# A change to a kernel

A Trainium2 kernel in Tile for eight cores. Each change is traced through the code before it is run; then its result is given, and at the end why.

## The inputs

From the reference program:

~~~python
kernel_name = 'mk_macaron_d1_jaxref_r4_5c4b86'
~~~

The reference program's inputs, by name, type and shape, before any split over the cores:

~~~text
L0_attn_x: bfloat16 [2, 2048, 256]
L0_attn_W_dq: bfloat16 [256, 64]
L0_attn_W_uq: bfloat16 [64, 256]
L0_attn_W_dkv: bfloat16 [256, 64]
L0_attn_W_uk: bfloat16 [64, 256]
L0_attn_W_uv: bfloat16 [64, 256]
L0_attn_W_o: bfloat16 [256, 256]
L0_ffn_wqkv: bfloat16 [2, 256, 1536]
L0_ffn_q_scale: bfloat16 [2, 64]
L0_ffn_k_scale: bfloat16 [2, 64]
L0_ffn_wo: bfloat16 [2, 512, 256]
L0_ffn_ln_g: bfloat16 [2, 256]
L0_ffn_ln_b: bfloat16 [2, 256]
L0_ffn_w1: bfloat16 [2, 256, 1364]
L0_ffn_b1: bfloat16 [2, 1364]
L0_ffn_w2: bfloat16 [2, 682, 256]
L0_ffn_b2: bfloat16 [2, 256]
~~~

## The kernel

This version passes the check below. Parts that the changes do not touch are left out, as marked.

~~~python
import ml_dtypes
import numpy as np
import concourse.bass as bass
from concourse import mybir
A = mybir.ActivationFunctionType
O = mybir.AluOpType
X = mybir.AxisListType.X
F16 = mybir.dt.float16
F32 = mybir.dt.float32
BF = mybir.dt.bfloat16
GROUP = [list(range(8))]
T = 512
HALO = 128
# ... lines 14 to 22 left out
def _tables():
# ... lines 24 to 26 left out
    pos = np.arange(-HALO, T, dtype=np.float64)
    ang = pos[None] * inv[:, None]
    sc = base[:, None] ** ((pos[None] - 192) / 64)
    cq, sq = 8.0 * np.cos(ang) * sc, 8.0 * np.sin(ang) * sc
    ck, sk = np.cos(ang) / sc, np.sin(ang) / sc
    rep = lambda t: np.tile(t, (4, 1))
    rope = np.stack([rep(cq), rep(sq), rep(ck), rep(sk)], 1).astype(np.float32)
    eye = np.eye(128)
    kk, qq = np.arange(128)[:, None], np.arange(128)[None]
    tri = np.where(kk <= qq, 0.0, NEG)
# ... lines 37 to 39 left out
    mats = np.concatenate([m.astype(np.float64) for m in (eye, eye - 1 / 256, -np.ones((128, 128)) / 256, np.ones((128, 128)) / 256, blk, -eye / MSC, tri.T, tri, kbias)], 1)
    return rope.astype(np.float16), mats.astype(ml_dtypes.bfloat16)
class Net:
    def __init__(self, tc, ins, outs, P, PS):
        self.tc, self.nc, self.ins, self.outs, self.P, self.PS = tc, tc.nc, ins, outs, P, PS
    def big(self, dt=F32, shape=None):
        return self.PS.tile(shape or [128, 2, 512], dt, name="big", tag="big", bufs=self.nbig)
    def one(self, dt=F32, shape=None):
        return self.PS.tile(shape or [128, 512], dt, name="one", tag="one", bufs=self.none)
    def tmp(self, shape, dt, tag, bufs=2):
        return self.P.tile(shape, dt, name=tag, tag=tag, bufs=bufs)
    def keep(self, shape, dt, name):
        return self.P.tile(shape, dt, name=name, tag=name, bufs=1)
    def after(self, inst, prev, why):
        self.tc.add_manual_dep(inst.ins, prev.ins.name, mybir.DependencyInfo(mybir.DependencyClass.NoSync, mybir.DependencyReason.DATA), reason=why)
    def setup(self):
        nc, ins, keep = self.nc, self.ins, self.keep
        rope, mats = _tables()
        nc.scalar.preload_act_table_set("natural_log_exp_and_others")
        xin = keep([128, 4, 256], BF, "xin")
        nc.sync.dma_start(out=xin[:], in_=ins["L0_attn_x"].rearrange("a (t p) d -> p (a t) d", p=128))
        self.xin = xin
        matb = keep([128, 1025], BF, "matb")
# ... lines 63 to 65 left out
        self.eyeb, self.cen, self.mcen, self.var1, self.blk, self.meye = [mat(i) for i in range(6)]
        self.triq, self.trik = mat(6), mat(7)
        self.tri2 = matb[:, None, 768:1024].rearrange("p a (b c) -> p a b c", b=2).to_broadcast([128, 2, 2, 128])
        self.raw, self.wqkv, self.wqk = [], [], []
        wsrc = [ins["L0_ffn_wqkv"][l].rearrange("(k p) f -> p k f", p=128) for l in range(2)]
        self.raw = [self.tmp([128, 2, 1024], BF, "raw", 2) for l in range(2)]
        self.wqkv = [keep([128, 2, 512], BF, f"wv{l}") for l in range(2)]
        nc.sync.dma_start(out=self.raw[0][:], in_=wsrc[0][:, :, 0:1024])
        rows = keep([48, 128], BF, "rows")
        nc.gpsimd.memset(rows[:], 0.0)
        for n, r in (("L0_ffn_q_scale", 0), ("L0_ffn_k_scale", 4)):
            nc.gpsimd.dma_start(out=rows[r:r + 4, :].rearrange("r (j d) -> r j d", j=4), in_=ins[n].rearrange("l (h d) -> (l h) d", h=2)[:, None, :].to_broadcast([4, 4, 32]))
        for n, r in (("L0_ffn_ln_g", 8), ("L0_ffn_ln_b", 12), ("L0_ffn_b2", 16)):
            nc.gpsimd.dma_start(out=rows[r:r + 4, :], in_=ins[n].rearrange("l (k p) -> (l k) p", p=128))
        b1d = ins["L0_ffn_b1"]
        for l in range(2):
            for g in range(2):
                nc.gpsimd.dma_start(out=rows[20 + 11 * l + 5 * g:25 + 11 * l + 5 * g, :], in_=b1d[l, 682 * g:682 * g + 640].rearrange("(c p) -> c p", p=128))
            nc.gpsimd.dma_start(out=rows[30 + 11 * l:31 + 11 * l, :].rearrange("r (g f) -> r g f", g=2)[:, :, 0:42], in_=b1d[l:l + 1, :].rearrange("l (g f) -> l g f", g=2)[:, :, 640:682])
        ropef = keep([128, 4, HALO + T], F16, "ropef")
        rope_d = nc.inline_tensor(rope)
        nc.scalar.dma_start(out=ropef[:], in_=rope_d[:, :, :])
        self.ropef = ropef
        cst = keep([128, 4], F32, "cst")
        flag_d = nc.inline_tensor(np.tile(np.array([0, 1, 1, 1, 0, 1, 1, 1], np.float32)[:, None], (1, 128)))
        pid = nc.scalar.partition_id()
        nc.scalar.dma_start(out=cst[:, 3:4], in_=flag_d[bass.ds(pid, 1), :].rearrange("a p -> p a"))
        nc.vector.memset(cst[:, 1:2], 1e-5)
        nc.vector.memset(cst[:, 2:3], 1e-30)
        self.kbias, self.eps, self.tiny, self.flag = cst[:, 0:1], cst[:, 1:2], cst[:, 2:3], cst[:, 3:4]
        nc.scalar.dma_start(out=self.wqkv[0][:], in_=wsrc[0][:, :, 1024:1536])
# ... lines 97 to 103 stand in the diff
        eye16 = keep([128, 128], F16, "eye16")
        nc.vector.tensor_copy(eye16[:], self.eyeb)
        self.eye16 = eye16[:]
        nc.vector.tensor_copy(cst[:, 0:1], matb[:, 1024:1025])
        self.x16 = keep([128, 2, 1 + HALO + T], F16, "x16")
# ... lines 109 to 116 stand in the diff
        self.hT = keep([128, 6, T], F16, "hT")
        nc.gpsimd.memset(self.hT[:, 5, :], 0.0)
        self.load_x()
        self.cols = keep([128, 48], F32, "cols")
        self.colb = keep([128, 48], BF, "colb")
        tp = self.one(BF, [128, 48])
        nc.tensor.transpose(tp[:], rows[:], self.eyeb[0:48, 0:48])
        nc.vector.tensor_copy(self.cols[:], tp[:])
        nc.vector.tensor_copy(self.colb[:], tp[:])
        self.b2 = lambda l, k: self.cols[:, 16 + 2 * l + k:17 + 2 * l + k]
        self.prep_qk(0)
    def prep_qk(self, l):
        nc, keep = self.nc, self.keep
        wp = keep([128, 2, 2, 2, 2, 128], BF, f"wqk{l}")
# ... lines 131 to 145 stand in the diff
        eng.dma_start(out=self.w1b[l][:], in_=ins["L0_ffn_w1"][l].rearrange("(k p) f -> p k f", p=128))
        eng.dma_start(out=self.wo[l][:], in_=ins["L0_ffn_wo"][l].rearrange("(k p) f -> p k f", p=128))
        nc.gpsimd.memset(self.w2[l][:, 5, :], 0.0)
        eng.dma_start(out=self.w2[l][:, 0:5, :], in_=ins["L0_ffn_w2"][l, 0:640].rearrange("(k p) f -> p k f", p=128))
        eng.dma_start(out=self.w2[l][0:42, 5, :], in_=ins["L0_ffn_w2"][l, 640:682])
    def prep_ff(self, l):
        nc, keep, w1b = self.nc, self.keep, self.w1b[l]
        w1 = keep([128, 2, 11, 128], F16, f"w1s{l}")
        w1p = keep([128, 2, 128], BF, f"w1p{l}")
        nc.gpsimd.memset(w1p[:], 0.0)
        for g in range(2):
            nc.gpsimd.tensor_copy(w1p[:, :, 64 * g:64 * g + 42], w1b[:, :, 682 * g + 640:682 * g + 682])
        for k in range(2):
            lg = self.cols[:, 8 + 2 * l + k:9 + 2 * l + k]
            nc.vector.tensor_scalar(w1[:, k, 0:10, :].rearrange("p (g c) f -> p g (c f)", g=2), w1b[:, k, :].rearrange("p (g f) -> p g f", g=2)[:, :, 0:640], lg, None, op0=O.mult)
            nc.vector.tensor_scalar(w1[:, k, 10, :], w1p[:, k, :], lg, None, op0=O.mult)
        pb = self.one()
        for c in range(11):
            for k in range(2):
                if c < 10:
                    o = 128 * c if c < 5 else 682 + 128 * (c - 5)
                    lh = w1b[:, k, o:o + 128]
                else:
                    lh = w1p[:, k, :]
                nc.tensor.matmul(pb[:, c:c + 1], lh, self.colb[:, 12 + 2 * l + k:13 + 2 * l + k], start=(k == 0), stop=(k == 1))
        b1 = keep([128, 11], F32, f"b1{l}")
        nc.vector.tensor_tensor(b1[:], pb[:, 0:11], self.cols[:, 20 + 11 * l:31 + 11 * l], op=O.add)
        self.w1[l], self.b1[l] = w1, b1
    def load_mla(self):
        nc, ins, keep = self.nc, self.ins, self.keep
        wd = keep([128, 2, 128], BF, "wd")
        nc.sync.dma_start(out=wd[:, :, 0:64], in_=ins["L0_attn_W_dq"].rearrange("(k p) f -> p k f", p=128))
        nc.sync.dma_start(out=wd[:, :, 64:128], in_=ins["L0_attn_W_dkv"].rearrange("(k p) f -> p k f", p=128))
        wu = keep([128, 2, 64], BF, "wu")
        wuv = keep([128, 2, 32], BF, "wuv")
        nc.gpsimd.memset(wu[:], 0.0)
        nc.gpsimd.memset(wuv[:], 0.0)
        for h in range(2):
            nc.sync.dma_start(out=wu[0:64, h, 32 * h:32 * h + 16], in_=ins["L0_attn_W_uq"][:, 16 * h:16 * h + 16])
        nc.sync.dma_start(out=wu[64:128, 0, :].rearrange("p (h d) -> p h d", h=2)[:, :, 0:16], in_=ins["L0_attn_W_uk"].rearrange("p (h d) -> p h d", h=2))
        nc.sync.dma_start(out=wuv[64:128, :, 0:16], in_=ins["L0_attn_W_uv"].rearrange("p (h d) -> p h d", h=2))
        nc.gpsimd.tensor_scalar(wu[0:64], wu[0:64], 0.25, None, op0=O.mult)
        woA = keep([128, 2, 256], BF, "woA")
        nc.sync.dma_start(out=woA[:], in_=ins["L0_attn_W_o"].rearrange("(k p) f -> p k f", p=128))
# ... lines 190 to 213 stand in the diff
        nc.gpsimd.tensor_copy(send[:], self.x16[:, :, T:T + 129])
        ev = self.tmp([128, 8, 2, 129], F16, "hev", 1)
        with tc.collective(replica_groups=GROUP, shared_outs=[ev[:]], sems=1) as cc:
            (recv,) = cc.sems
            cc.remote_dma_broadcast_einops(ev[:], send[:], remote_sem=recv, repeat="R p k f -> S p R k f")
            cc.wait_inc(recv, 16, acquire=[ev[:]])
        slot = (nc.vector.partition_id() + 7) % 8
        nc.vector.tensor_scalar(self.x16[:, :, 0:129], ev[:, bass.ds(slot, 1), :, :].rearrange("p a k f -> p (a k) f"), self.flag, None, op0=O.mult)
    def col_exchange(self):
        nc, tc = self.nc, self.tc
        send = self.tmp([128, 2], F16, "csend")
        nc.vector.tensor_copy(send[:, 0:1], self.xm16[:, 1, T:T + 1])
        nc.vector.tensor_copy(send[:, 1:2], self.xm16[:, 1, T:T + 1])
        ev = self.tmp([128, 8, 2], F16, "cev")
        with tc.collective(replica_groups=GROUP, shared_outs=[ev[:]], sems=1) as cc:
            (recv,) = cc.sems
            cc.remote_dma_broadcast_einops(ev[:], send[:], remote_sem=recv, repeat="R p f -> S p R f")
# ... lines 231 to 239 stand in the diff
        for h in range(2):
            nc.tensor.matmul(ss[:], self.blk, sq[:, h, :], start=(h == 0), stop=(h == 1))
        rn = self.tmp([128, w], F32, "rs")
# ... lines 243 to 327 stand in the diff
        for k in range(2):
            nc.tensor.matmul(ps[:], self.xcols(k, 128 * (t - 1), 128), self.wqkv[l][:, k, :], start=(k == 0), stop=(k == 1))
        nc.scalar.activation(self.vA[:, t, :, 0:64], ps[:].rearrange("p (h d) -> p h d", h=8), A.Copy)
    def attend(self, i0):
# ... lines 332 to 353 stand in the diff
            for h in range(8):
                pr = probs[h // 2]
                ov = o[:, h // 4, 65 * (h % 4):65 * (h % 4) + 65]
                for kt in range(2):
                    nc.tensor.matmul(ov, pr[:, 2 * (h % 2) + qi, kt, :], self.vA[:, i0 + qi + kt, h, :], start=(kt == 0), stop=(kt == 1))
            rl = self.tmp([128, 2, 4], F32, "rl")
            og = o[:, :, 0:260].rearrange("p b (h d) -> p b h d", h=4)
            nc.vector.reciprocal(rl[:], og[:, :, :, 64])
            ot = self.tmp([128, 2, 4, 64], F16, "o16")
            nc.vector.tensor_tensor(ot[:], og[:, :, :, 0:64], rl[:, :, :, None].to_broadcast([128, 2, 4, 64]), op=O.mult)
            tp = self.one(F16, [128, 4, 128])
            for k in range(4):
                nc.tensor.transpose(tp[:, k, :], ot[:].rearrange("p b h d -> p (b h d)")[:, 128 * k:128 * k + 128], self.eye16)
            i = i0 + qi
            nc.vector.tensor_copy(self.oT[:, :, 128 * i:128 * i + 128], tp[:])
    def own16(self):
# ... lines 370 to 391 stand in the diff
        c16 = self.keep([128, T], F16, "c16")
        nc.scalar.activation(c16[:], cp[:], A.Copy)
        call = self.tmp([128, 8, T], F16, "wide", 1)
        with tc.collective(replica_groups=GROUP, shared_outs=[call[:]], sems=1) as cc:
            (recv,) = cc.sems
            cc.remote_dma_broadcast_einops(call[:], c16[:], remote_sem=recv, repeat="R p f -> S p R f")
            cc.wait_inc(recv, 16, acquire=[call[:]])
        self.QT = QT = [self.tmp([128, 2048], F16, "QT0", 1), self.tmp([128, 2048], F16, "oT", 1)]
        self.KT = KT = self.keep([128, 2048], F16, "KT")
        self.VT = VT = self.keep([128, 2, 16, 64], BF, "VT")
        wuv = self.wuv[:].rearrange("p h d -> p (h d)")
        for qb in range(4):
            sl = slice(512 * qb, 512 * qb + 512)
            qs = self.big()
            ks = self.one()
            for b in range(2):
                nc.tensor.matmul(ks[64 * b:64 * b + 64, :], self.wu[64:128, 0, :], call[64:128, 4 * b + qb, :], start=True, stop=True)
                for h in range(2):
                    nc.tensor.matmul(qs[64 * b:64 * b + 64, h, :], self.wu[0:64, h, :], call[0:64, 4 * b + qb, :], start=True, stop=True)
            nc.scalar.activation(KT[:, sl], ks[:], A.Identity, bias=self.kbias)
            nc.vector.tensor_copy(QT[0][:, sl], qs[:, 0, :])
            nc.scalar.activation(QT[1][:, sl], qs[:, 1, :], A.Copy)
        for b in range(2):
            for hf in range(2):
                pv = self.one()
                for kt in range(8):
                    nc.tensor.matmul(pv[:, 64 * kt:64 * kt + 64], call[64:128, 4 * b + 2 * hf + kt // 4, 128 * (kt % 4):128 * (kt % 4) + 128], wuv[64:128, :], start=True, stop=True)
                nc.vector.tensor_copy(VT[:, b, 8 * hf:8 * hf + 8, :], pv[:].rearrange("p (t d) -> p t d", t=8))
        nc.gpsimd.memset(VT[:].rearrange("p b t (h d) -> p (b t h) d", h=2)[:, :, 16:17], 1.0)
        self.mp = [self.keep([128, 2, 4, 32], BF, f"mp{i}") for i in range(4)]
        for t in self.mp:
# ... lines 423 to 431 stand in the diff
                    for f in lst[len(lst) * i // n:len(lst) * (i + 1) // n]:
                        f()
        orecv = self.keep([128, 4, 256], F16, "orecv")
        od = self.keep([128, 8, 4, 32], F16, "od")
        with tc.collective(replica_groups=GROUP, shared_outs=[od[:]], sems=1) as cc:
            (recv,) = cc.sems
# ... lines 438 to 444 stand in the diff
                nc.tensor.transpose(tp[:, 128 * t:128 * t + 128], orecv[:, t, 128 * k:128 * k + 128], self.eye16)
            nc.scalar.activation(oT[:, k, :], tp[:], A.Copy)
        ps = self.big()
        for m in range(2):
# ... lines 449 to 461 stand in the diff
                for j in range(2):
                    r = slice(64 * j, 64 * j + 64)
                    nc.tensor.matmul(s[:, j, 0:w], QT[g2][r, 128 * i:128 * i + 128], KT[r, 512 * kb:512 * kb + w], start=True, stop=True, skip_group_check=True)
                if kb == nkb - 1:
                    for j in range(2):
                        nc.tensor.matmul(s[:, j, w - 128:w], self.eyeb, self.triq, start=False, stop=True, skip_group_check=True)
                nc.vector.tensor_reduce(mx[:, 2 * g2:2 * g2 + 2, kb:kb + 1], s[:, :, 0:w], axis=X, op=O.max)
            def fold(nkb=nkb, mx=mx, mp=mp):
                for h in range(2):
                    nc.vector.tensor_reduce(mp[:, h, h::2, 16:17], mx[:, 2 * h:2 * h + 2, 0:nkb], axis=X, op=O.max)
            steps += [lambda kb=kb, g2=g2, f=scores: f(kb, g2) for kb in range(nkb) for g2 in range(2)]
            steps.append(fold)
        def augment():
            q = slice(256 * qb, 256 * qb + 256)
            for h in range(2):
# ... lines 477 to 483 stand in the diff
    def mla_out(self, qb):
        nc, QT, KT, VT = self.nc, self.QT, self.KT, self.VT
# ... lines 486 to 504 stand in the diff
                state["ov"] = self.PS.tile([128, 256], F32, name="acc", tag="acc", bufs=1)
            ov = state["ov"]
            pr = state[m, g2]
            for kk in range(2):
                kt = 2 * m + kk
                lo = 0 if m < last or kk == 0 else 128
                for j in range(2):
                    g = 2 * j + g2
                    nc.tensor.matmul(ov[32 * g:32 * g + 32, lo:256], VT[:, j, kt, 32 * g2:32 * g2 + 32], pr[:, j, 256 * kk:256 * kk + 256 - lo], start=(kt == 0), stop=True, skip_group_check=True)
        def finish():
            of = self.tmp([128, 256], F32, "of", 1)
            nc.scalar.activation(of[:], state["ov"][:], A.Copy)
            tp = self.one(shape=[128, 2, 4, 32])
            for t in range(2):
                nc.tensor.transpose(tp[:, t, :, :].rearrange("p g d -> p (g d)"), of[:, 128 * t:128 * t + 128], self.eye32)
            rl = self.tmp([128, 2, 4], F32, "rl2")
            nc.vector.reciprocal(rl[:], tp[:, :, :, 16])
            qb2, t0 = qb // 2, 2 * (qb % 2)
            for b in range(2):
                dst = self.osend[:, 4 * b + qb2, t0:t0 + 2, :].rearrange("p t (h d) -> p t h d", h=2)
                nc.vector.tensor_tensor(dst, tp[:, :, 2 * b:2 * b + 2, 0:16], rl[:, :, 2 * b:2 * b + 2, None].to_broadcast([128, 2, 2, 16]), op=O.mult)
        units = [(m, g2) for m in range(last + 1) for g2 in range(2)]
# ... lines 527 to 533 left out
        steps.append(finish)
        return steps
    def finish(self):
        nc, tc = self.nc, self.tc
        z = self.tmp([128, 2, T], BF, "zb")
        nc.scalar.activation(z[:], self.x32[:], A.Copy)
        zt = self.keep([128, 4, 256], BF, "zt")
        for t in range(4):
            tp = self.one(BF, [128, 256])
            for k in range(2):
                nc.tensor.transpose(tp[:, 128 * k:128 * k + 128], z[:, k, 128 * t:128 * t + 128], self.eyeb)
            nc.vector.tensor_copy(zt[:, t, :], tp[:])
        every = self.tmp([128, 8, 4, 256], BF, "wide", 1)
        with tc.collective(replica_groups=GROUP, shared_outs=[every[:]], sems=1) as cc:
            (recv,) = cc.sems
            cc.remote_dma_broadcast_einops(every[:], zt[:], remote_sem=recv, repeat="R p t f -> S p R t f")
            cc.wait_inc(recv, 16, acquire=[every[:]])
        nc.sync.dma_start(out=self.outs[0].rearrange("a (s t p) d -> p (a s) t d", p=128, t=4), in_=every[:])
    def load_x(self):
        nc = self.nc
        tp = self.big(BF, [128, 2, 512])
        for t in range(4):
            for k in range(2):
                nc.tensor.transpose(tp[:, k, 128 * t:128 * t + 128], self.xin[:, t, 128 * k:128 * k + 128], self.eyeb)
        nc.vector.tensor_copy(self.x32[:], tp[:])
def kernel(tc, ins, outs):
    with tc.sbuf_pool(name="sb", bufs=1) as P:
        n = Net(tc, ins, outs, P, None)
        def stage(name, nbig, none, *fs):
            with tc.psum_pool(name=name, bufs=1) as PS:
# ... lines 564 to 569 stand in the diff
~~~

## The check

Each version is built for the chip and then run in the instruction-level simulator with its race detector on. The run must end, and the outputs must be finite and agree with the reference within bounds. A version can fail by a data race, a semaphore race, a deadlock, NaN or inf, wrong values, a read of memory that it has not written, or a refusal by the build. The simulator fills memory that was never written with NaN and refuses most reads of bytes that still belong to an earlier tile. Tile gives a tile its slot at its first write; tiles of one tag take their slots in the order in which the code first writes them, while other ready work may be reordered; a deadlock over slots is found when the kernel is built. The race detector takes semaphore waits and drains, with what follows from them, as order. Queue order serves between TensorE's matmuls and transposes, except in the row-tile case below; on another engine it does not order a compute instruction's write after an earlier compute instruction's read, whatever the distance. It also counts as data races, when nothing orders them, two engines on one PSUM bank and 32-partition quadrant, reads included; two matmuls from different row tiles of one tiling mode into one bank and quadrant; and two Pool instructions in which different Q7 cores both read or both write the same 16 partitions, the cores being counted from each operand's start partition. A wait on an engine's compute instruction covers its earlier compute instructions. Most reads of SBUF or PSUM bytes last written under another tensor's name are refused, padding included.

## Change 1, to the kernel above

~~~diff
--- before.py
+++ after.py
@@ -97,7 +97,7 @@
         self.wo = [keep([128, 4, 256], BF, f"wo{l}") for l in range(2)]
         self.w2 = [keep([128, 6, 256], BF, f"w2{l}") for l in range(2)]
         self.w1, self.b1, self.w1b = [None, None], [None, None], [None, None]
-        self.wqk, self.tq, self.tk = [None, None], [None, None], [None, None]
+        self.wqk, self.tab, self.tah = [None, None], [None, None], [None, None]
         self.load_ff(0, nc.sync)
         nc.sync.dma_start(out=self.raw[1][:], in_=wsrc[1][:, :, 0:1024])
         nc.scalar.dma_start(out=self.wqkv[1][:], in_=wsrc[1][:, :, 1024:1536])
@@ -109,8 +109,7 @@
         self.xm16 = keep([128, 2, 1 + T], F16, "xm16")
         self.r32 = keep([128, 2, T], F32, "r32")
         self.x32 = keep([128, 2, T], F32, "x32")
-        self.qT = [keep([128, 2, T], F16, f"qT{p}") for p in range(2)]
-        self.kT = [keep([128, 2, HALO + T], F16, f"kT{p}") for p in range(2)]
+        self.QK = [keep([128, 2, 2, HALO + T], F16, f"QK{p}") for p in range(2)]
         self.vA = keep([128, 5, 8, 65], F16, "vA")
         nc.vector.memset(self.vA[:, 1:5, :, 64:65], 1.0)
         nc.vector.tensor_copy(self.vA[:, 0, :, 64:65], self.flag[:, None, :].to_broadcast([128, 8, 1]))
@@ -131,15 +130,16 @@
         for two in range(2):
             nc.vector.tensor_copy(wp[:].rearrange("p k w q t (h d) -> p (k w q) t h d", h=4)[:, :, two, :, :],
                                   self.raw[l][:].rearrange("p k (w h t d) -> p (k w) h t d", w=4, h=4, t=2)[:, :, :, two, :])
-        tq = keep([128, 2, 2, T], F16, f"tq{l}")
-        tk = keep([128, 2, 2, HALO + T], F16, f"tk{l}")
+        eng = nc.vector if l == 0 else nc.gpsimd
+        tab = keep([128, 2, 2, 2, T], F16, f"tab{l}")
+        tah = keep([128, 2, 2, HALO], F16, f"tah{l}")
         for t in range(2):
             for h in range(2):
-                nc.vector.tensor_scalar(tk[:, t, h, :], self.ropef[:, 2 + t, :], self.cols[:, 4 + 2 * l + h:5 + 2 * l + h], None, op0=O.mult)
-        for t in range(2):
-            for h in range(2):
-                nc.vector.tensor_scalar(tq[:, t, h, :], self.ropef[:, t, HALO:], self.cols[:, 2 * l + h:2 * l + h + 1], None, op0=O.mult)
-        self.wqk[l], self.tq[l], self.tk[l] = wp, tq, tk
+                cq, ck = self.cols[:, 2 * l + h:2 * l + h + 1], self.cols[:, 4 + 2 * l + h:5 + 2 * l + h]
+                eng.tensor_scalar(tab[:, t, h, 0, :], self.ropef[:, t, HALO:], cq, None, op0=O.mult)
+                eng.tensor_scalar(tab[:, t, h, 1, :], self.ropef[:, 2 + t, HALO:], ck, None, op0=O.mult)
+                eng.tensor_scalar(tah[:, t, h, :], self.ropef[:, 2 + t, 0:HALO], ck, None, op0=O.mult)
+        self.wqk[l], self.tab[l], self.tah[l] = wp, tab, tah
     def load_ff(self, l, eng):
         nc, ins = self.nc, self.ins
         self.w1b[l] = self.tmp([128, 2, 1364], BF, "w1b", 1)
@@ -190,24 +190,25 @@
         eye32 = keep([128, 128], F32, "eye32")
         nc.gpsimd.tensor_copy(eye32[:], self.eyeb)
         self.wd, self.wu, self.wuv, self.woA, self.eye32 = wd, wu, wuv, woA, eye32[:]
-    def norm(self, src):
-        nc = self.nc
-        xc = self.big()
+    def norm(self, src, w):
+        nc = self.nc
+        xc = self.big() if w == T else self.one(shape=[128, 2, w])
         for k in range(2):
             nc.tensor.matmul(xc[:, k, :], self.cen, src(k), start=True, stop=False)
             nc.tensor.matmul(xc[:, k, :], self.mcen, src(1 - k), start=False, stop=True)
-        sq = self.tmp([128, 2, T], BF, "sq")
+        sq = self.tmp([128, 2, w], BF, "sq")
         nc.scalar.activation(sq[:], xc[:], A.Square)
-        va = self.one()
+        va = self.one(shape=[128, w])
         for k in range(2):
             nc.tensor.matmul(va[:], self.var1, sq[:, k, :], start=(k == 0), stop=(k == 1))
-        rs = self.tmp([128, T], F32, "rs")
+        rs = self.tmp([128, w], F32, "rs")
         nc.scalar.activation(rs[:], va[:], A.Ln, bias=self.eps)
-        nc.scalar.activation(rs[:], rs[:], A.Exp, scale=-0.5)
-        return xc, rs
-    def normed(self, src, out):
-        xc, rs = self.norm(src)
-        self.nc.vector.tensor_tensor(out, xc[:], rs[:, None, :].to_broadcast([128, 2, T]), op=O.mult)
+        last = nc.scalar.activation(rs[:], rs[:], A.Exp, scale=-0.5)
+        return xc, rs, last
+    def normed(self, src, out, w):
+        xc, rs, last = self.norm(src, w)
+        self.nc.vector.tensor_tensor(out, xc[:], rs[:, None, :].to_broadcast([128, 2, w]), op=O.mult)
+        return last
     def halo_exchange(self):
         nc, tc = self.nc, self.tc
         send = self.tmp([128, 2, 129], F16, "hsend")
@@ -231,9 +232,8 @@
             cc.wait_inc(recv, 16, acquire=[ev[:]])
         slot = (nc.vector.partition_id() + 7) % 8
         nc.vector.tensor_scalar(self.xm16[:, 1, 0:1], ev[:, bass.ds(slot, 1), 0:1].rearrange("p a f -> p (a f)"), self.flag, None, op0=O.mult)
-    def rope(self, ps, dst, tab, n, groups):
-        nc = self.nc
-        w = groups * n
+    def rope(self, ps, w, cos, sin, dst):
+        nc = self.nc
         sq = self.tmp([128, 2, w], BF, "sq")
         nc.scalar.activation(sq[:], ps, A.Square)
         ss = self.one(shape=[128, w])
@@ -243,85 +243,115 @@
         nc.scalar.activation(rn[:], ss[:], A.Ln, bias=self.tiny)
         nc.scalar.activation(rn[:], rn[:], A.Exp, scale=-0.5)
         qn = self.tmp([128, 2, w], F16, "qn")
-        for h in range(2):
-            nc.vector.scalar_tensor_tensor(qn[:, h, :], rn[:], 1e12, ps[:, h, :], op0=O.min, op1=O.mult)
+        nc.vector.scalar_tensor_tensor(qn[:], rn[:, None, :].to_broadcast([128, 2, w]), 1e12, ps, op0=O.min, op1=O.mult)
         m1 = self.tmp([128, 2, w], F16, "m1")
         m2 = self.tmp([128, 2, w], F16, "m2")
-        for h in range(2):
-            v = lambda t: t[:, h, :].rearrange("p (g n) -> p g n", g=groups)
-            c = tab[:, 0, h, None, :].to_broadcast([128, groups, n])
-            s = tab[:, 1, h, None, :].to_broadcast([128, groups, n])
-            nc.vector.tensor_tensor(v(m1), v(qn), c, op=O.mult)
-            nc.gpsimd.tensor_tensor(v(m2), v(qn), s, op=O.mult)
-        for g in range(groups):
-            sl = slice(g * n, g * n + n)
-            nc.vector.tensor_tensor(dst(g)[:, 0, :], m1[:, 0, sl], m2[:, 1, sl], op=O.subtract)
-            nc.vector.tensor_tensor(dst(g)[:, 1, :], m1[:, 1, sl], m2[:, 0, sl], op=O.add)
+        v = lambda t: t[:].rearrange("p h (g n) -> p h g n", g=2)
+        nc.vector.tensor_tensor(v(m1), v(qn), cos, op=O.mult)
+        nc.gpsimd.tensor_tensor(v(m2), v(qn), sin, op=O.mult)
+        dst(0, v(m1)[:, 0], v(m2)[:, 1], O.subtract)
+        dst(1, v(m1)[:, 1], v(m2)[:, 0], O.add)
     def qk_w(self, l, which, p, half, k):
         return self.wqk[l][:, k, which, p, half, :]
     def xcols(self, k, lo, n):
         c = 129 + lo - k
         return self.x16[:, k, c:c + n]
-    def layer(self, l):
-        nc = self.nc
-        for p in range(2):
-            for which, dst, tab, off in ((1, self.kT[p], self.tk[l][:, :, :, HALO:], HALO), (0, self.qT[p], self.tq[l], 0)):
-                ps = self.big()
-                for h in range(2):
-                    for k in range(2):
-                        nc.tensor.matmul(ps[:, h, :], self.qk_w(l, which, p, h, k), self.xcols(k, 0, T), start=(k == 0), stop=(k == 1))
-                self.rope(ps, lambda g, dst=dst, off=off: dst[:, :, off:off + T], tab, T, 1)
-        for t in range(1, 5):
-            self.vproj(l, t)
-        ps = self.big(shape=[128, 2, 256])
+    def proj(self, l, p, hf):
+        nc, o = self.nc, 256 * hf
+        ps = self.big()
+        for h in range(2):
+            for qk in range(2):
+                for k in range(2):
+                    nc.tensor.matmul(ps[:, h, 256 * qk:256 * qk + 256], self.qk_w(l, qk, p, h, k), self.xcols(k, o, 256), start=(k == 0), stop=(k == 1))
+        tab = self.tab[l]
+        def dst(h, a, b, op):
+            nc.vector.tensor_tensor(self.QK[p][:, h, :, HALO + o:HALO + o + 256], a, b, op=op)
+        self.rope(ps[:], 512, tab[:, 0, :, :, o:o + 256], tab[:, 1, :, :, o:o + 256], dst)
+    def proj_halo(self, l):
+        nc = self.nc
+        ps = self.one(shape=[128, 2, 256])
         for h in range(2):
             for p in range(2):
                 for k in range(2):
                     nc.tensor.matmul(ps[:, h, 128 * p:128 * p + 128], self.qk_w(l, 1, p, h, k), self.xcols(k, -HALO, HALO), start=(k == 0), stop=(k == 1))
-        self.rope(ps, lambda g: self.kT[g][:, :, 0:HALO], self.tk[l][:, :, :, 0:HALO], HALO, 2)
+        tah = self.tah[l]
+        def dst(h, a, b, op):
+            for p in range(2):
+                nc.vector.tensor_tensor(self.QK[p][:, h, 1, 0:HALO], a[:, p, :], b[:, p, :], op=op)
+        bc = lambda t: tah[:, t, :, None, :].to_broadcast([128, 2, 2, HALO])
+        self.rope(ps[:], 256, bc(0), bc(1), dst)
+    def layer(self, l):
+        nc = self.nc
+        self.oT = self.tmp([128, 4, T], F16, "oT", 1)
+        self.proj_halo(l)
         self.vproj(l, 0)
-        self.oT = self.tmp([128, 4, T], F16, "oT", 1)
-        for i0 in (2, 0):
-            self.attend(i0)
-        if self.w1[l] is None:
-            if l == 1:
-                self.load_ff(1, nc.sync)
-                self.load_mla()
-            self.prep_ff(l)
-            if l == 0:
-                self.prep_qk(1)
-        wo = self.big()
-        for m in range(2):
+        for hf in range(2):
+            for p in range(2):
+                self.proj(l, p, hf)
+            for t in (1, 2):
+                self.vproj(l, 2 * hf + t)
+            self.attend(2 * hf)
+            self.wo_half(l, hf)
+            if hf == 0 and self.w1[l] is None:
+                if l == 1:
+                    self.load_ff(1, nc.sync)
+                    self.load_mla()
+                self.prep_ff(l)
+                if l == 0:
+                    self.prep_qk(1)
+        self.col_exchange()
+        h16, last = [None, None], None
+        for hf in (1, 0):
+            h16[hf] = self.tmp([128, 2, 256], F16, "h16")
+            o = 256 * hf
+            last = self.normed(lambda k: self.xm16[:, k, 1 - k + o:1 - k + o + 256], h16[hf][:], 256)
+        for hf in (1, 0):
+            last = self.feed(l, hf, h16[hf], last)
+            if hf == 0:
+                pre = nc.scalar.preload_act_table_set("natural_log_exp_and_others")
+                self.after(pre, last, "table set after the last gelu")
+            self.feed_out(l, hf)
+            if hf == 1 and l == 0:
+                self.halo_exchange()
+    def wo_half(self, l, hf):
+        nc, sl = self.nc, slice(256 * hf, 256 * hf + 256)
+        wo = self.one(shape=[128, 2, 256])
+        for m in (1, 0):
             for k in range(4):
-                nc.tensor.matmul(wo[:, m, :], self.wo[l][:, k, 128 * m:128 * m + 128], self.oT[:, k, :], start=(k == 0), stop=(k == 3))
-        for m in (1, 0):
-            nc.vector.tensor_tensor(self.r32[:, m, :], wo[:, m, :], self.r32[:, m, :], op=O.add)
-            nc.scalar.activation(self.xm16[:, m, 1:1 + T], self.r32[:, m, :], A.Copy)
-        self.col_exchange()
-        h16 = self.tmp([128, 2, T], F16, "h16")
-        self.normed(lambda k: self.xm16[:, k, 1 - k:1 - k + T], h16[:])
+                nc.tensor.matmul(wo[:, m, :], self.wo[l][:, k, 128 * m:128 * m + 128], self.oT[:, k, sl], start=(k == 0), stop=(k == 3))
+        nc.vector.tensor_tensor(self.r32[:, :, sl], wo[:], self.r32[:, :, sl], op=O.add)
+        nc.scalar.activation(self.xm16[:, :, 1 + 256 * hf:257 + 256 * hf], self.r32[:, :, sl], A.Copy)
+    def feed(self, l, hf, h16, prev):
+        nc, sl, b1 = self.nc, slice(256 * hf, 256 * hf + 256), self.b1[l]
         mm = lambda c, out: [nc.tensor.matmul(out, self.w1[l][:, k, c, :], h16[:, k, :], start=(k == 0), stop=(k == 1)) for k in range(2)]
-        b1 = self.b1[l]
         for c in (10, 0, 1, 2, 3, 4):
-            gg = self.tmp([128, T], F16, "gg", 3)
+            gg = self.tmp([128, 256], F16, "gg", 3)
+            ps = self.one(shape=[128, 2, 256])
             if c == 10:
-                ps = self.one()
-                mm(10, ps[:])
-                nc.scalar.activation(gg[0:42, :], ps[64:106, :], A.Gelu, bias=b1[64:106, 10:11])
-                nc.vector.scalar_tensor_tensor(self.hT[0:42, 5, :], ps[0:42, :], b1[0:42, 10:11], gg[0:42, :], op0=O.add, op1=O.mult)
+                mm(10, ps[:, 0, :])
+                g = nc.scalar.activation(gg[0:42, :], ps[64:106, 0, :], A.Gelu, bias=b1[64:106, 10:11])
+                nc.vector.scalar_tensor_tensor(self.hT[0:42, 5, sl], ps[0:42, 0, :], b1[0:42, 10:11], gg[0:42, :], op0=O.add, op1=O.mult)
+                if prev is not None:
+                    self.after(g, prev, "gelu after the other table set")
             else:
-                ps = self.big()
                 mm(5 + c, ps[:, 1, :])
                 mm(c, ps[:, 0, :])
-                last = nc.scalar.activation(gg[:], ps[:, 1, :], A.Gelu, bias=b1[:, 5 + c:6 + c])
-                nc.vector.scalar_tensor_tensor(self.hT[:, c, :], ps[:, 0, :], b1[:, c:c + 1], gg[:], op0=O.add, op1=O.mult)
-        pre = nc.scalar.preload_act_table_set("natural_log_exp_and_others")
-        self.after(pre, last, "table set after the last gelu")
-        y = self.big()
+                g = nc.scalar.activation(gg[:], ps[:, 1, :], A.Gelu, bias=b1[:, 5 + c:6 + c])
+                nc.vector.scalar_tensor_tensor(self.hT[:, c, sl], ps[:, 0, :], b1[:, c:c + 1], gg[:], op0=O.add, op1=O.mult)
+                if prev is not None:
+                    self.after(g, prev, "gelu after the other table set")
+        return g
+    def feed_out(self, l, hf):
+        nc, sl = self.nc, slice(256 * hf, 256 * hf + 256)
+        y = self.one(shape=[128, 2, 256])
         for m in range(2):
             for k in range(6):
-                nc.tensor.matmul(y[:, m, :], self.w2[l][:, k, 128 * m:128 * m + 128], self.hT[:, k, :], start=(k == 0), stop=(k == 5))
-            nc.vector.scalar_tensor_tensor(self.r32[:, m, :], y[:, m, :], self.b2(l, m), self.r32[:, m, :], op0=O.add, op1=O.add)
+                nc.tensor.matmul(y[:, m, :], self.w2[l][:, k, 128 * m:128 * m + 128], self.hT[:, k, sl], start=(k == 0), stop=(k == 5))
+            nc.vector.scalar_tensor_tensor(self.r32[:, m, sl], y[:, m, :], self.b2(l, m), self.r32[:, m, sl], op0=O.add, op1=O.add)
+        if l == 0:
+            nc.scalar.activation(self.own16()[:, :, sl], self.r32[:, :, sl], A.Copy)
+        else:
+            nc.vector.scalar_tensor_tensor(self.x32[:, :, sl], self.r32[:, :, sl], 0.5, self.x32[:, :, sl], op0=O.mult, op1=O.add)
     def vproj(self, l, t):
         nc = self.nc
         ps = self.one()
@@ -332,22 +362,18 @@
         nc = self.nc
         probs = []
         for p in range(2):
-            ss = [self.big(), self.big()]
             for jj in range(2):
+                s = self.big()
                 for j in range(2):
-                    nc.tensor.matmul(ss[jj][:, j, :].rearrange("p (a b c) -> p a b c", a=2, b=2), self.eyeb, self.tri2, start=True, stop=True, skip_group_check=True)
-            for qi in range(2):
-                for kt in range(2):
-                    c = 256 * qi + 128 * kt
-                    i = i0 + qi
+                    nc.tensor.matmul(s[:, j, :].rearrange("p (a b c) -> p a b c", a=2, b=2), self.eyeb, self.tri2, start=True, stop=True, skip_group_check=True)
+                for kt, i, c, n in ((i0, i0, 0, 128), (i0 + 1, i0, 128, 256), (i0 + 2, i0 + 1, 384, 128)):
                     for h in range(2):
-                        for g in range(4):
-                            r = slice(32 * g, 32 * g + 32)
-                            nc.tensor.matmul(ss[g // 2][:, g % 2, c:c + 128], self.kT[p][r, h, 128 * (i + kt):128 * (i + kt) + 128],
-                                             self.qT[p][r, h, 128 * i:128 * i + 128], start=False, stop=True, skip_group_check=True)
-            for jj in range(2):
+                        for j in range(2):
+                            r = slice(64 * jj + 32 * j, 64 * jj + 32 * j + 32)
+                            nc.tensor.matmul(s[:, j, c:c + n], self.QK[p][r, h, 1, 128 * kt:128 * kt + 128],
+                                             self.QK[p][r, h, 0, HALO + 128 * i:HALO + 128 * i + n], start=False, stop=True, skip_group_check=True)
                 pr = self.tmp([128, 4, 2, 128], BF, "probs", 7)
-                nc.scalar.activation(pr[:].rearrange("p a b c -> p (a b c)"), ss[jj][:].rearrange("p a b -> p (a b)"), A.Exp)
+                nc.scalar.activation(pr[:].rearrange("p a b c -> p (a b c)"), s[:].rearrange("p a b -> p (a b)"), A.Exp)
                 probs.append(pr)
         for qi in range(2):
             o = self.big()
@@ -370,22 +396,23 @@
         return self.x16[:, :, 129:129 + T]
     def ffn(self):
         nc = self.nc
-        t16 = self.tmp([128, 2, T], F16, "h16")
+        t16 = self.tmp([128, 2, T], F16, "t16", 1)
         nc.scalar.activation(t16[:], self.x32[:], A.Copy)
-        xc, rs = self.norm(lambda k: t16[:, k, :])
-        rb = rs[:, None, :].to_broadcast([128, 2, T])
-        nc.vector.tensor_tensor(self.r32[:], xc[:], rb, op=O.mult)
+        for hf in (1, 0):
+            sl = slice(256 * hf, 256 * hf + 256)
+            xc, rs, _ = self.norm(lambda k: t16[:, k, sl], 256)
+            nc.vector.tensor_tensor(self.r32[:, :, sl], xc[:], rs[:, None, :].to_broadcast([128, 2, 256]), op=O.mult)
+            nc.scalar.activation(self.own16()[:, :, sl], self.r32[:, :, sl], A.Copy)
+            if hf == 1:
+                self.halo_exchange()
         for l in range(2):
-            nc.scalar.activation(self.own16(), self.r32[:], A.Copy)
-            self.halo_exchange()
             self.layer(l)
-        nc.vector.scalar_tensor_tensor(self.x32[:], self.r32[:], 0.5, self.x32[:], op0=O.mult, op1=O.add)
     def mla(self):
         nc, tc = self.nc, self.tc
-        x1 = self.tmp([128, 2, T], F16, "h16")
+        x1 = self.tmp([128, 2, T], F16, "t16", 1)
         nc.scalar.activation(x1[:], self.x32[:], A.Copy)
-        y = self.tmp([128, 2, T], F16, "h16")
-        self.normed(lambda k: x1[:, k, :], y[:])
+        y = self.tmp([128, 2, T], F16, "QT0", 1)
+        self.normed(lambda k: x1[:, k, :], y[:], T)
         cp = self.one()
         for k in range(2):
             nc.tensor.matmul(cp[:], self.wd[:, k, :], y[:, k, :], start=(k == 0), stop=(k == 1))
@@ -423,9 +450,10 @@
             nc.gpsimd.memset(t[:], 0.0)
         self.osend = osend = self.keep([128, 8, 4, 32], F16, "osend")
         work = []
-        for qb in range(9):
-            p1 = self.mla_max(qb) if qb < 8 else []
-            p2 = self.mla_out(qb - 1) if qb else []
+        order = [2, 4, 6, 7, 5, 3, 1, 0]
+        for t in range(9):
+            p1 = self.mla_max(order[t], t) if t < 8 else []
+            p2 = self.mla_out(order[t - 1]) if t else []
             n = max(len(p1), len(p2))
             for i in range(n):
                 for lst in (p2, p1):
@@ -438,7 +466,7 @@
             cc.remote_dma_broadcast_einops(od[:], osend[:], remote_sem=recv, rearrange="R p S t d -> S p R t d")
             cc.wait_inc(recv, 16, acquire=[od[:]])
         nc.vector.tensor_copy(orecv[:].rearrange("p t (r d) -> p r t d", r=8), od[:])
-        oT = self.tmp([128, 2, T], F16, "h16")
+        oT = self.tmp([128, 2, T], F16, "QT0", 1)
         for k in range(2):
             tp = self.one(F16, [128, 512])
             for t in range(4):
@@ -449,13 +477,13 @@
             for k in range(2):
                 nc.tensor.matmul(ps[:, m, :], self.woA[:, k, 128 * m:128 * m + 128], oT[:, k, :], start=(k == 0), stop=(k == 1))
         nc.vector.tensor_tensor(self.x32[:], ps[:], self.x32[:], op=O.add)
-    def mla_max(self, qb):
+    def mla_max(self, qb, turn):
         nc, QT, KT = self.nc, self.QT, self.KT
         steps = []
         for i in (2 * qb, 2 * qb + 1):
             nkb = i // 4 + 1
             mx = self.tmp([128, 4, 4], F32, "mx", 3)
-            mp = self.mp[i % 4]
+            mp = self.mp[2 * (turn % 2) + i % 2]
             def scores(kb, g2, i=i, nkb=nkb, mx=mx):
                 w = 512 if kb < nkb - 1 else 128 * (i % 4 + 1)
                 s = self.big()
@@ -477,7 +505,7 @@
                 qa = self.one(shape=[128, 256])
                 nc.tensor.matmul(qa[:], self.eye16, QT[h][:, q], start=True, stop=True, skip_group_check=True)
                 for t in range(2):
-                    nc.tensor.matmul(qa[:, 128 * t:128 * t + 128], self.mp[(2 * qb + t) % 4][:, h].rearrange("p a b -> p (a b)"), self.meye, start=False, stop=True, skip_group_check=True)
+                    nc.tensor.matmul(qa[:, 128 * t:128 * t + 128], self.mp[2 * (turn % 2) + t][:, h].rearrange("p a b -> p (a b)"), self.meye, start=False, stop=True, skip_group_check=True)
                 nc.scalar.activation(QT[h][:, q], qa[:], A.Copy)
         steps.append(augment)
         return steps
@@ -486,19 +514,20 @@
         last = qb
         state = {}
         def probs(m, g2):
-            s = self.big()
+            s = [self.one(), self.one()]
             w = 512 if m < last else 384
             for kk in range(2):
                 kt = 2 * m + kk
                 lo = 0 if m < last or kk == 0 else 128
                 for j in range(2):
                     r = slice(64 * j, 64 * j + 64)
-                    nc.tensor.matmul(s[:, j, 256 * kk:256 * kk + 256 - lo], KT[r, 128 * kt:128 * kt + 128], QT[g2][r, 256 * qb + lo:256 * qb + 256], start=True, stop=True, skip_group_check=True)
+                    nc.tensor.matmul(s[j][:, 256 * kk:256 * kk + 256 - lo], KT[r, 128 * kt:128 * kt + 128], QT[g2][r, 256 * qb + lo:256 * qb + 256], start=True, stop=True, skip_group_check=True)
                 if m == last:
                     for j in range(2):
-                        nc.tensor.matmul(s[:, j, 256 * kk:256 * kk + 128], self.eyeb, self.trik, start=False, stop=True, skip_group_check=True)
+                        nc.tensor.matmul(s[j][:, 256 * kk:256 * kk + 128], self.eyeb, self.trik, start=False, stop=True, skip_group_check=True)
             pr = self.tmp([128, 2, 512], BF, "probs", 7)
-            nc.scalar.activation(pr[:, :, 0:w], s[:, :, 0:w], A.Exp)
+            for j in range(2):
+                nc.scalar.activation(pr[:, j, 0:w], s[j][:, 0:w], A.Exp)
             state[m, g2] = pr
         def values(m, g2):
             if "ov" not in state:
@@ -564,6 +593,6 @@
                 n.PS, n.nbig, n.none = PS, nbig, none
                 for f in fs:
                     f()
-        stage("ps0", 3, 2, n.setup, n.ffn)
-        stage("ps1", 3, 1, n.mla)
-        stage("ps2", 3, 2, n.ffn, n.finish)
+        stage("ps0", 2, 4, n.setup, n.ffn)
+        stage("ps1", 2, 3, n.mla)
+        stage("ps2", 2, 4, n.ffn, n.finish)
~~~

### Trace

1. The hunks in order.
- `setup`: `tq`/`tk` become `tab`/`tah`; `qT`, `kT` become `QK[p]`, [128, 2, 2, 640] F16.
- `prep_qk`: the tables are built on Vector for l=0 and on Pool for l=1.
- `norm`/`normed`: width `w`; `xc` comes from tag `one` when w is 256; the Exp instruction is returned.
- `rope`: one instruction spans both halves and two groups; `dst` is a callback.
- `layer`: split into `proj`, `proj_halo`, `wo_half`, `feed`, `feed_out` on 256-token halves; `halo_exchange` moves between the halves.
- `attend`: one `big` tile per `jj`; three key blocks with widths 128, 256, 128.
- `ffn`, `mla`: tags `t16` and `QT0` instead of `h16`; halves in `ffn`.
- `mla`: order `[2,4,6,7,5,3,1,0]`, with `mp` indexed by turn.
- `mla_out`: two `one` tiles instead of a `big`.
- `stage`: (2,4), (2,3), (2,4).

2. PSUM. `big` takes two banks and `one` takes one. ps0 and ps2: 2·2+4 = 8. ps1: 2·2+3 plus `acc` = 8. All eight banks are used and none is exceeded. `one(shape=[128,2,256])` in F32 is 2048 bytes, exactly one bank.

3. SBUF. `tab` is 8192 and `tah` 1024, together 9216 per layer; the old 4096+5120 is the same. `QK` is 5120 per p against 2048+2560, so +1024 in all. `h16` 4096 becomes 2·1024 plus `t16` 2048, so 0. `gg` falls from 3·1024 to 3·512, so -1536. The net is -512, so space does not grow.

4. Tables. `ropef` rows are cq, sq, ck, sk. `tab[:, t, h, 0, :]` takes row `t` from HALO with column `2*l+h`; `tab[:, t, h, 1, :]` takes row `2+t` with column `4+2*l+h`; `tah` takes the halo part of row `2+t`. These are the old products. For l=1 Pool reads `ropef` and `cols` in SBUF from partition 0 and writes SBUF from partition 0. No PSUM operand is involved, and each Q7 core keeps its own 16 partitions, so no pair of cores crosses. The scalar is an F32 [128, 1] column. The Trainium skill does not give a Pool rule against that form; it stays as a small risk.

5. `proj(l,p,hf)`. For h=0, bank 0 receives qk=0 in columns 0:256 (k=0 start, k=1 stop), then qk=1 in 256:512. Does the second start destroy the first group? By the Trainium skill's PSUM page a start clears bits and not data, and the first group is already closed. Moving data: hf=1, k=0 reads x16 columns 385:641, and the tile has 641. hf=0, k=1 reads 128:384; column 128 belongs to the halo written by `halo_exchange`. In bounds.

6. `rope`. `v` gives [128, h, g, w/2]. In `proj`, g is q/k with 256 each, matching `tab[:, 0, :, :, o:o+256]`. Outputs are m1[0]-m2[1] and m1[1]+m2[0], as before. `scalar_tensor_tensor` has one SBUF tensor and one PSUM tensor, so the limit of one PSUM input holds. In `proj_halo` g is p, w is 256, `bc(t)` is [128,2,2,128], and `dst` writes `QK[p][:, h, 1, 0:HALO]` from `a[:, p, :]`; the projection placed p at column 128·p. Consistent.

7. Is an unwritten part of `QK` read? `QK[:, h, 0, 0:128]` is never written. Queries in `attend` start at `HALO + 128 * i`, lowest 128. Keys at i0=0 are blocks 0, 1, 2, columns 0:384: the halo and HALO+0..255, written by `proj_halo` and `proj` with hf=0. At i0=2 they are blocks 2, 3, 4, columns 256:640, written by both halves. Never touched, so closed.

8. `attend` columns. Layout is 256·qi+128·kt. Key i0 with query i0 goes to 0; key i0+1 with queries i0 and i0+1 goes to 128:384, which is (qi 0, kt 1) and (qi 1, kt 0); key i0+2 goes to 384:512. Correct. The mask matmul sets the bits of all 512 columns first, so the `start=False` ones add.

9. Row tiles. For jj=0, j=0 uses rows 0:32 in bank 0 and j=1 uses rows 32:64 in bank 1; for jj=1 they are rows 64:96 and 96:128. Each bank sees one 32-row tile plus the full-height mask, which is another mode. The next user of a slot follows the Exp that read it. In `mla_out`, `s[j]` holds rows 64j only, beside the full-height mask at the last m, so two banks still separate two row tiles.

10. Values. `vproj(l,0)` precedes both halves; hf=0 makes t=1,2 and hf=1 makes 3,4. `attend(0)` reads vA 0..2, `attend(2)` reads 2..4. `wo_half` then reads the `oT` columns just written.

11. One-bank tiles shared by engines. In `feed`, the matmuls into `ps[:, 1, :]` and `ps[:, 0, :]` are both written before the gelu, so the same-bank tracking puts the gelu after both; the Vector read needs `gg`, hence follows the gelu. In `feed_out`, Vector reads `y[:, 0, :]` before the m=1 matmuls start in that same bank. Could they collide? Both accesses are to one tensor's bank by two engines, which Tile serializes. The m=1 start leaves old data and m=0 is consumed already.

12. `xm16`. `wo_half` writes 1:257 and 257:513; `col_exchange` sends column 512, after both halves. Norm for o=256 reads 257:513 and 256:512; for o=0 it reads 1:257 and 0:256, column 0 from the exchange. All written.

13. Early `halo_exchange`. It sends x16 columns 512:641; the hf=1 copy of `own16` writes 385:641. Does the send need the hf=0 half? 512 exceeds 384, so no. The later hf=0 write covers 129:385, and the received halo 0:129. The exchange sits at the same place in every core's code. In l=1 no exchange occurs and `x32` gets its 0.5·r32 by half.

14. Manual dependencies. In `feed(hf=1)`, each gelu follows the Exp of the hf=0 norm, which is traced earlier with earlier `one` slots. In `feed(hf=0)` each gelu follows the last gelu of hf=1. The preload follows the last gelu. All edges point backward in code, so they add no cycle. `proj_halo` of l=1 needs only the early halo, so could its Exp run among the gelus? It could. By the Trainium skill's ScalarE page, a back-end pass puts a load before every activation that needs one, so the cost is table switches, not values.

15. Slots. Simultaneously needed `one` tiles are at most two: `xc` and `va`, `ps` and `ss` in `proj_halo`, or `s[0]`, `s[1]`. Limits are 4, 3, 4. `big`: a projection holds one; `attend` releases each `s` at its Exp and each `o` at its `tensor_tensor`. `h16` needs two and has two. `QT0`: `y` ends at the `cp` matmuls before QT[0] is first written; the last `oT` is written after the osend collective, when QT[0] is finished. Releasing `xc` needs the later `va`, and releasing `ps` in `proj_halo` needs the later `ss`; the limits hold both.

16. MLA order. All of 0..7 occur once, at t=8 `mla_out(0)` runs. Turn 0 (qb=2): i=4,5 use mp[0], mp[1]; augment reads mp[0+t]. Turn 1 (qb=4): mp[2], mp[3]. Turn 7 (qb=0): mp[2], mp[3]. Matching on both sides. Is another qb's QT changed? Augment rewrites only its own 256 columns, and KT is fixed. `osend` is indexed from qb, so order is irrelevant. Lines 527 to 533 are left out, but the printed calls keep their interface.

17. `mla_out` probabilities: w is 384 for the last m; kk=1 fills 256:384, and both `j` activations write what `values` reads.

18. Weighing: no fault survives. The riskiest new access is the split `y` bank, with Vector reading one half before TensorE writes the other; same-bank tracking closes it. Next is the unwritten q halo of `QK`, closed by `HALO + 128 * i`. The remaining doubt is the Pool `tensor_scalar` with a column scalar and the builder's scheduling. The forecast is that it passes.

Verdict before the run: it passes the check (chance of passing: 85 in 100).

### Result

The version read memory that it had not written, or went out of bounds.

~~~text
concourse.bass_interp.WorkerFailure: Worker process crashed during simulation: 1 (exit code 1), 2 (exit code 1), 3 (exit code 1), 4 (exit code 1), 5 (exit code 1), 6 (exit code 1), 7 (exit code 1), 8 (exit code 1)
Worker 1 raised RuntimeError: Attempt to read data for sbuf tensor wo1_136 (id: 16) accessed memory that's uninitialized
(The other workers' errors are in this exception's `raised`, and on stderr.)
~~~

## Trying a fix

Worker 1 reports a read of wo1_136 (id 16), the tile wo1 that `setup` allocates as self.wo[1]; all eight workers crashed. `setup` only runs `self.load_ff(0, nc.sync)`, so self.wo[1] is filled solely by `self.load_ff(1, nc.sync)` in `layer(1)`. Change 1 places `self.wo_half(l, hf)` above that block. At l=1, hf=0 its matmuls therefore read self.wo[1] before any DMA into it has been traced, and there is no earlier write to wait for. The old layer loaded first and multiplied afterwards. The repair must put the load ahead of the first wo_half. Moving the call below the block restores this and keeps the deferred load. The other layer-1 weights are in order: prep_qk(1) runs in layer 0, and prep_ff precedes feed.

~~~diff
--- before.py
+++ after.py
@@ -292,5 +292,4 @@
                 self.vproj(l, 2 * hf + t)
             self.attend(2 * hf)
-            self.wo_half(l, hf)
             if hf == 0 and self.w1[l] is None:
                 if l == 1:
@@ -300,4 +299,5 @@
                 if l == 0:
                     self.prep_qk(1)
+            self.wo_half(l, hf)
         self.col_exchange()
         h16, last = [None, None], None
~~~

With the load traced first, the matmuls of `wo_half(1, 0)` wait for the DMA into self.wo[1]. No tile is added, so space is unchanged. The slot of w1b was last read by prep_ff(0), which stays earlier, and pb in `prep_ff` is released by its Vector read before wo needs a slot. The remaining risk is a fault hidden behind this crash, such as one in the reordered attention or in the earlier halo exchange. Chance of passing: 85 in 100.

The patched version passed the check.

The run confirms that the crash came from the order of load and use, and shows no second fault; the patched version was not run on a chip. The patch cures the fault and keeps the change's halves and deferred load. It also moves `self.prep_ff(l)`, `self.prep_qk(1)` and `self.load_mla()` ahead of the first `self.wo_half(l, hf)` of their layer, which the fault did not require; moving `self.load_ff(1, nc.sync)` alone was not tried.

## Why change 1 failed

The rule that decides the case comes from the check: a matmul may not read weights from memory that has not been written. Tile derives its dependencies from the access history, so a DMA that stands after the matmuls in the code becomes a write after their read, and no wait can put it first. Before the change, the block `if self.w1[l] is None:` stood above the `wo` matmuls and protected them.

A chip would be harmed (not run): the first half's layer 1 output projection would multiply by whatever those SBUF bytes held.

The trace in hindsight. Step 10 went wrong. It ended at "`wo_half` then reads the `oT` columns just written" and checked only the moving operand; the stationary one, `self.wo[l][:, k, 128 * m:128 * m + 128]`, was assumed loaded. Step 1 noted that `layer` was split, but not that the projection had moved above the lazy load. Tracing both operands at l=1, hf=0 would have shown it. Step 18's "no fault survives" is false for the same reason.

Step 9 holds. Between two matmuls in one bank and quadrant, the check counts a race only if they come from different row tiles of one tiling mode, and in `attend` each bank has one 32-row tile beside the full-height mask. In `mla_out`, `s = [self.one(), self.one()]` gives each j its own tile.

Step 15's claim that "at most two" `one` tiles are needed together holds. It does not list `feed` and `attend`, but each needs only one at a time, and the patched version keeps those counts.

To carry over. When a loop is split into halves and a consumer moves above a lazy, conditional load, trace every operand of the consumer, weights included, on the first trip of each layer, and find the instruction that wrote it earlier in code order.
